# A change to a kernel

A Trainium2 kernel in raw Bass. Each change is traced through the code before it is run; then its result is given, and at the end why.

## The inputs

From the reference program:

~~~python
kernel_name = 'mk_adj_ffn_d4_adj_r2_3319c2'
~~~

The reference program's inputs, by name, type and shape:

~~~text
x: float32 [1354, 128]
adj: float32 [1354, 1354]
L0_gnn_W: float32 [128, 128]
L0_ffn_ln_w: float32 [128]
L0_ffn_ln_b: float32 [128]
L0_ffn_W: float32 [128, 128]
L0_ffn_b: float32 [128]
L1_gnn_W: float32 [128, 128]
L1_gnn_b: float32 [128]
L1_ffn_ln1_w: float32 [128]
L1_ffn_ln2_w: float32 [128]
L1_ffn_wq: float32 [128, 128]
L1_ffn_wk: float32 [64, 128]
L1_ffn_wv: float32 [64, 128]
L1_ffn_wo: float32 [128, 128]
L1_ffn_router_w: float32 [8, 128]
L1_ffn_w1: float32 [8, 341, 128]
L1_ffn_w2: float32 [8, 128, 341]
L1_ffn_w3: float32 [8, 341, 128]
L2_gnn_W: float32 [128]
L2_ffn_router_w1: float32 [128, 64]
L2_ffn_router_b1: float32 [64]
L2_ffn_router_w2: float32 [64, 6]
L2_ffn_router_b2: float32 [6]
L2_ffn_expert_w1: float32 [6, 128, 128]
L2_ffn_expert_b1: float32 [6, 128]
L2_ffn_expert_w2: float32 [6, 128, 128]
L2_ffn_expert_b2: float32 [6, 128]
L2_ffn_expert_w3: float32 [6, 128, 128]
L2_ffn_expert_b3: float32 [6, 128]
L3_gnn_W: float32 [128, 128]
L3_ffn_Wr: float32 [128, 8]
L3_ffn_br: float32 [8]
L3_ffn_W1: float32 [8, 128, 128]
L3_ffn_b1: float32 [8, 128]
L3_ffn_g1: float32 [8, 128]
L3_ffn_be1: float32 [8, 128]
L3_ffn_m1: float32 [8, 128]
L3_ffn_v1: float32 [8, 128]
L3_ffn_W2: float32 [8, 128, 128]
L3_ffn_b2: float32 [8, 128]
L3_ffn_g2: float32 [8, 128]
L3_ffn_be2: float32 [8, 128]
L3_ffn_m2: float32 [8, 128]
L3_ffn_v2: float32 [8, 128]
L3_ffn_Wo: float32 [8, 128, 128]
L3_ffn_bo: float32 [8, 128]
~~~

## The kernel

This version passes the check below. Parts that the changes do not touch are left out, as marked.

~~~python
from contextlib import ExitStack
import numpy as np
import concourse.bass as bass
from concourse import mybir
F32 = mybir.dt.float32
F32R = mybir.dt.float32r
ALU = mybir.AluOpType
ACT = mybir.ActivationFunctionType
AX = mybir.AxisListType
P = 128
T = 1354
NT = -(-T // P)
TP = NT * P
GROUPS = [range(4 * g, min(4 * g + 4, NT)) for g in range(-(-NT // 4))]
NG = len(GROUPS)
WIDTH = [P * len(g) for g in GROUPS]
COLS = [slice(512 * g, 512 * g + WIDTH[g]) for g in range(NG)]
# ... lines 18 to 22 left out
HID = 3 * P
# ... lines 24 to 28 left out
HEADS, KV_HEADS, HD = 4, 2, 32
def tile(buf, t):
    return buf[:, t * P:(t + 1) * P]
# ... lines 32 to 50 left out
def expert_slots(eng, experts, lag, work, after=None):
# ... lines 52 to 57 left out
        if after and n in after:
# ... lines 59 to 67 left out
def build(nc, d, out, adj_lo_dram):
    ctx = ExitStack()
    with ctx:
        def sb(name, shape, dt=F32):
            return ctx.enter_context(nc.sbuf_tensor(name, shape, dt))
        def sem(name):
            return ctx.enter_context(nc.semaphore(name))
# ... lines 75 to 78 left out
        split_hi = sb("split_hi", [P, TP], F32R)
        split_lo = sb("split_lo", [P, TP], F32R)
        R = [sb(f"work{i}", [P, TP]) for i in range(5)]
        ident = sb("ident", [P, P])
        ident_r = sb("ident_r", [P, P], F32R)
        ones = sb("ones", [P, P])
# ... lines 85 to 106 left out
        k_pad = sb("k_pad", [P, 1])
        mxc = sb("mxc", [P, NT * HEADS, NG])
# ... lines 109 to 116 left out
        descend = sb("descend", [P, 8])
        rt = sb("rt", [P, 6, NT])
        w_raw = R[0][:, 0:2 * HID]
        w_hi = [sb(f"w_hi{i}", [P, 2 * HID], F32R) for i in range(2)]
        w_lo = [sb(f"w_lo{i}", [P, 2 * HID], F32R) for i in range(2)]
# ... lines 122 to 127 stand in the diff
        par3 = sb("par3", [P, 4, 8])
        bn = sb("bn", [P, 10, 8])
        r2_w1 = sb("r2_w1", [P, P])
        r2_hi = sb("r2_hi", [P, P], F32R)
        r2_lo = sb("r2_lo", [P, P], F32R)
# ... lines 133 to 153 left out
        PS = [ctx.enter_context(nc.psum_tensor(f"bank{b}", [P, 512], F32)) for b in range(8)]
# ... lines 155 to 159 left out
        s_adj_out = sem("adj_lo_stored")
# ... lines 161 to 196 left out
        s_tt = sem("operand_transposed")
        s_thi = sem("operand_hi_ready")
        s_tlo = sem("operand_lo_ready")
        s_small2 = sem("small2_loaded")
# ... lines 201 to 207 left out
        s_v = sem("v_projected")
        s_vc = sem("v_copied")
        s_qr = sem("q_roped")
        s_qh = sem("q_hi_ready")
        s_ql = sem("q_lo_ready")
        s_kr = sem("k_roped")
        s_kh = sem("k_hi_ready")
        s_kl = sem("k_lo_ready")
        s_stack = sem("qk_stacked")
# ... lines 217 to 219 left out
        s_mt = sem("max_transposed")
        s_mrow = sem("max_rows_placed")
        s_sc = sem("scores_ready")
        s_e = sem("exp_ready")
# ... lines 224 to 229 stand in the diff
        s_lgp = sem("router_product")
        s_lg = sem("logits_shifted")
        s_ex = sem("router_exp")
        s_wgt = sem("expert_weights_ready")
# ... lines 234 to 260 left out
        QS = [adj_lo[:, h, :] for h in range(HEADS)]
        KS = [adj_lo[:, HEADS + v, :] for v in range(KV_HEADS)]
        QH, QL, KHL = (adj_lo[:, HEADS + KV_HEADS + n, :] for n in range(3))
        VA = R[0][:].rearrange("p (t v c) -> p t v c", v=KV_HEADS, c=2 * HD)
# ... lines 265 to 267 left out
        MT = R[4][:, 0:512].rearrange("p (t h c) -> p t h c", h=HEADS, c=HD)
        HB = [[R[1 + j][:, 512 * b:512 * b + 512] for j in range(3)] for b in range(2)]
        SB = [R[4][:, 512 * b:512 * b + 512] for b in range(2)]
        SMALL2 = [(a_w, "a_w"), (a_ln1, "a_ln1"), (a_ln2, "a_ln2"), (a_wo, "a_wo"), (a_router, "a_router"), (mask_f, "mask"),
                  (k_pad, "k_pad"), (descend, "descend"), (par2, "par2"), (bn, "bn"), (r2_w1, "r2_w1"), (r2_b1, "r2_b1"),
                  (r2_w2, "r2_w2"), (r2_b2, "r2_b2"), (r3_w, "r3_w"), (r3_b, "r3_b"), (b3, "b3")]
        def max_pieces(g, h):
            for t in GROUPS[g]:
                for c in range(g + 1):
                    yield t, 512 * c, (512 if c < g else (t - 4 * g + 1) * P), c
# ... lines 278 to 283 stand in the diff
        for g in range(NG):
            for h in range(HEADS):
                ahead = list(max_pieces(g + 1, h)) if g + 1 < NG else []
                steps = list(key_steps(g))
                for n, step in enumerate(steps):
# ... lines 289 to 293 left out
            if g + 1 < NG:
                schedule.append(("rows", g + 1, 0, None))
        block = ctx.enter_context(nc.Block())
        @block.sync
        def _(sp):
            for t, src in ((ident, "ident"), (f0_wt, "f0_wt"), (f0_lnw, "f0_lnw"), (f0_lnb, "f0_lnb"), (f0_b, "f0_b")):
                sp.dma_start(t[:], d[src]).then_inc(s_small, 16)
            sp.dma_start(x[:].rearrange("p (t c) -> p t c", c=P),
                         d["x"].rearrange("(t p) c -> p t c", p=P)).then_inc(s_x, 16)
            for k in range(NT):
                if k >= 4:
                    sp.wait_ge(s_adj_lo, k - 3)
                sp.dma_start(R[k % 4][:], d["adj_t"][k * P:(k + 1) * P, :]).then_inc(s_adj[k % 4], 16)
            for t, src in ((gnn_w, "gnn_w"), (l1_bias, "l1_bias"), (l2_scale, "l2_scale")):
# ... lines 308 to 332 stand in the diff
            sp.wait_ge(s_adj_out, 16)
            sp.wait_ge(s_tt, 2 * NG)
            moe_up(0)
            sp.wait_ge(s_mlo, 1)
            moe_up(1)
            with sp.Fori(0, E1 // 2 - 1) as i:
                for s in range(2):
                    sp.wait_ge(s_mlo, i * 2 + (s + 2))
                    moe_up(i * 2 + (s + 2))
                    sp.wait_ge(s_my, i * 6 + 3 * (s + 1))
                    moe_down(i * 2 + (s + 2), s)
                    sp.dma_start(adj_lo[:, bass.ds(i * 2 + s, 1), :].bitcast(F32), adj_lo_dram[:, bass.ds(i * 2 + s, 1), :]).then_inc(s_reload, 16)
            sp.dma_start(adj_lo[:, E1 - 2:NT, :].bitcast(F32), adj_lo_dram[:, E1 - 2:NT, :]).then_inc(s_reload, 16)
            for n, experts, src in ((0, E2, "l2_w"), (1, E3, "l3_w")):
                sems = s_exp[n]
                loaded = (sems["even_loaded"], sems["odd_loaded"])
                def load(e, s):
                    sp.dma_start(w2[s].rearrange("p (a n) -> p a n", a=1), d[src][:, bass.ds(e, 1), :]).then_inc(loaded[s], 16)
                if n == 0:
                    sp.wait_ge(s_my, NG * E1)
                else:
                    sp.wait_ge(s_exp[0]["product3"], 3 * E2)
                load(0, 0)
                load(1, 1)
                with sp.Fori(0, experts // 2 - 1) as i:
                    for s in range(2):
                        sp.wait_ge(sems["product3"], i * 6 + 3 * (s + 1))
                        load(i * 2 + (s + 2), s)
        @block.tensor
        def _(pe):
            mm = nc.tensor.matmul
            pe.wait_ge(s_consts, 2)
            for k in range(NT):
                pe.wait_ge(s_adj_hi, k + 1)
                pe.wait_ge(s_adj_lo, k + 1)
                for g in range(NG):
                    mm(PS[g][:, 0:WIDTH[g]], ones_r[:], adj_hi[:, k, COLS[g]], start=(k == 0), stop=False)
                    last = mm(PS[g][:, 0:WIDTH[g]], ones_r[:], adj_lo[:, k, COLS[g]], start=False, stop=(k == NT - 1))
            last.then_inc(s_deg_row, 1)
            pe.wait_ge(s_f0_m, 2)
            mm(PS[7][:, 0:P], mean_w[:], f0_m[:], start=True, stop=True)
            mm(PS[7][:, P:2 * P], f0_lnb_b[:], f0_wt[:], start=True, stop=True).then_inc(s_f0_mm, 1)
# ... lines 375 to 397 left out
            def tile_product(k, c, first, end):
                dst = PS[c][:, 0:WIDTH[c]]
# ... lines 400 to 402 left out
            def self_product(k, stop=False):
                dst = tile(PS[k // 4], k % 4)
                mm(dst, tile(split_hi, k), ident_r[:], start=False, stop=False)
                return mm(dst, tile(split_lo, k), ident_r[:], start=False, stop=stop)
            def mix(q, w):
                for g in range(NG):
                    pe.wait_ge(s_aggt, NG * q + g + 1)
                    for t in GROUPS[g]:
                        dst = tile(PS[3 + g], t % 4)
                        if w is None:
                            last = nc.tensor.transpose(dst, tile(R[1], t), ident[:])
                        else:
                            last = mm(dst, tile(R[1], t), gnn_w[:, w, :], start=True, stop=True)
# ... lines 416 to 420 left out
            def slot(place, count, valid):
                if valid(2):
                    g = place(2)
                    pe.wait_ge(s_h2, count(2))
                    for n, t in enumerate(FG[g]):
                        last = nc.tensor.transpose(tile(PS[g], n), tile(R[0], t), ident[:])
                    last.then_inc(s_tr, 1)
                if valid(1):
                    g = place(1)
                    pe.wait_ge(s_ht, count(1))
                    for n, t in enumerate(FG[g]):
                        last = mm(tile(PS[NF + g], n), tile(R[2], t), f0_m[:], start=True, stop=True)
# ... lines 433 to 436 left out
            def transpose_operand(n):
                for g in range(NG):
# ... lines 439 to 441 left out
                    last.then_inc(s_tt, 1)
            def three(dst, a_hi, a_lo, b_hi, b_lo, start=True, stop=True):
                mm(dst, a_hi, b_hi, start=start, stop=False)
                mm(dst, a_hi, b_lo, start=False, stop=False)
                return mm(dst, a_lo, b_hi, start=False, stop=stop)
            transpose_operand(0)
            pe.wait_ge(s_wlo, 1)
            for g in range(NG):
                pe.wait_ge(s_tlo, NG if g == 1 else g + 1)
                if g == 2:
                    pe.wait_ge(s_kr, 1)
                banks = (0, 1, 2) if g == 1 else (3, 4, 5)
                for n, b in enumerate(banks):
                    w = slice(P * n, P * (n + 1))
                    last = three(PS[b][:, 0:WIDTH[g]], a_whi[:, w], a_wlo[:, w], split_hi[:, COLS[g]], split_lo[:, COLS[g]])
                last.then_inc(s_q, 1)
# ... lines 458 to 470 stand in the diff
                pe.wait_ge(s_e, n + 1)
                mm(PS[5 + (g * HEADS + h) % 2][0:2 * HD, o:WIDTH[g]], VA[:, kt, h // 2, :], PT[n % 3][:, 0:WIDTH[g] - o],
                   start=first_key, stop=last_key).then_inc(s_pv, 1)
            for kind, g, h, item in schedule:
                if kind == "max":
# ... lines 476 to 481 stand in the diff
                        last = mm(dst[:, width - P:width], ident_r[:], mask[:, 0:P], start=False, stop=True)
                    last.then_inc(s_mx, 1)
                    n_max += 1
                elif kind == "rows":
                    pe.wait_ge(s_m, g + 1)
                    for t in GROUPS[g]:
                        last = nc.tensor.transpose(tile(PS[7], t % 4), R[4][:, (t % 4) * P:(t % 4 + 1) * P], ident[:])
                    last.then_inc(s_mt, 1)
                elif kind == "key":
# ... lines 491 to 496 stand in the diff
                    diagonal = kt >= 4 * g
                    last = mm(dst[:, 0:WIDTH[g] - o], KS[h // 2][:, kt * P:(kt + 1) * P], QS[h][:, 512 * g + o:512 * g + WIDTH[g]],
                              start=True, stop=not diagonal)
                    if diagonal:
                        last = mm(dst[:, 0:P], ident_r[:], mask[:, P:2 * P], start=False, stop=True)
# ... lines 502 to 511 left out
            for g in range(NG):
                pe.wait_ge(s_y, g + 1)
                if g == 0:
                    pe.wait_ge(s_mxr, n_max)
                for t in GROUPS[g]:
                    last = mm(tile(PS[g], t % 4), tile(YT, t), a_wo[:], start=True, stop=True)
# ... lines 518 to 520 left out
            for t in range(NT):
                last = three(PS[6][:, t * 8:t * 8 + 8], tile(split_hi, t), tile(split_lo, t), a_rhi[:], a_rlo[:])
            last.then_inc(s_lgp, 1)
            def moe(unit):
                up, down = unit(0), unit(-1)
                if up:
# ... lines 527 to 529 left out
                    for j in range(3):
                        wait_count(pe, s_mh, up.n * 3 + (j - 1))
                        for b in (0, 2):
                            w = slice(HID * (b // 2) + P * j, HID * (b // 2) + P * (j + 1))
                            last = three(PS[b + (up.parity + j) % 2][:, 0:WIDTH[g]], w_hi[s][:, w], w_lo[s][:, w], split_hi[:, COLS[g]], split_lo[:, COLS[g]])
# ... lines 535 to 572 left out
            def expert_layer(n, experts):
                sems = s_exp[n]
                def work(unit):
                    one, two, three_ = unit(0), unit(-1), unit(-2)
                    if one:
                        if one.group == 0:
                            pe.wait_ge(sems["w1_lo"], one.expert + 1)
                        three(PS[one.parity][:, 0:WIDTH[one.group]], w_hi[one.slot][:, 0:P], w_lo[one.slot][:, 0:P],
                              split_hi[:, COLS[one.group]], split_lo[:, COLS[one.group]]).then_inc(sems["product1"], 1)
# ... lines 582 to 597 left out
            for g in range(NG):
                three(PS[3 + g][:, 0:WIDTH[g]], r2_hi[:], r2_lo[:], split_hi[:, COLS[g]], split_lo[:, COLS[g]]).then_inc(s_hid, 1)
            for t in range(NT):
                if t % 4 == 0:
                    pe.wait_ge(s_hidc, t // 4 + 1)
                last = mm(PS[6][:, t * 8:t * 8 + E2], R[1][0:64, t * P:(t + 1) * P], r2_w2[0:64, 0:E2], start=True, stop=True)
# ... lines 604 to 610 left out
            for t in range(NT):
                last = three(PS[6][:, t * 8:t * 8 + 8], tile(split_hi, t), tile(split_lo, t), r3_hi[:], r3_lo[:])
# ... lines 613 to 615 left out
        def _(act):
# ... lines 617 to 621 left out
            for k in range(NT):
                act.wait_ge(s_adj[k % 4], 16 * (k // 4 + 1))
                nc.scalar.activation(adj_hi[:, k, :], R[k % 4][:], ACT.Copy).then_inc(s_adj_hi, 1)
            act.wait_ge(s_deg_row, 1)
            for g in range(NG):
                ins = nc.scalar.activation(R[4][0:1, COLS[g]], PS[g][0:1, 0:WIDTH[g]], ACT.Copy)
            ins.then_inc(s_deg_sb, 1)
            def hi_part(n):
                for g in range(NG):
                    act.wait_ge(s_feat, NG * n + g + 1)
                    nc.scalar.activation(split_hi[:, COLS[g]], R[0][:, COLS[g]], ACT.Copy).then_inc(s_hi, 1)
            def copy_aggregate(q):
                for g in range(NG):
                    act.wait_ge(s_agg, NG * q + g + 1)
                    if q == 2:
                        ins = nc.scalar.activation(R[1][:, COLS[g]], PS[g][:, 0:WIDTH[g]], ACT.Identity, scale=l2_scale[:, 0:1])
                    else:
                        ins = nc.scalar.activation(R[1][:, COLS[g]], PS[g][:, 0:WIDTH[g]], ACT.Copy)
                    ins.then_inc(s_aggt, 1)
            hi_part(0)
            copy_aggregate(0)
            for g in range(NG):
                act.wait_ge(s_relu, g + 1)
# ... lines 645 to 650 stand in the diff
                    c = FCOLS[place(3)]
                    act.wait_ge(s_h1, count(3))
                    nc.scalar.activation(R[1][:, c], R[0][:, c], ACT.Sigmoid, scale=1 / GAIN).then_inc(s_sg, 1)
                if valid(4):
                    c = FCOLS[place(4)]
                    act.wait_ge(s_h, count(4))
                    nc.scalar.activation(R[1][:, c], R[0][:, c], ACT.Tanh, scale=1 / GAIN).then_inc(s_t, 1)
                if valid(2):
                    g = place(2)
# ... lines 660 to 665 stand in the diff
                act.wait_ge(s_pre, g + 1)
                nc.scalar.activation(R[2][:, COLS[g]], R[2][:, COLS[g]], ACT.Tanh).then_inc(s_tanh1, 1)
            def squares(n):
                for g in range(NG):
                    if n == 0:
# ... lines 671 to 676 left out
            def operand_hi(n):
                for g in range(NG):
                    act.wait_ge(s_tt, NG * n + g + 1)
                    nc.scalar.activation(split_hi[:, COLS[g]], PS[g][:, 0:WIDTH[g]], ACT.Copy).then_inc(s_thi, 1)
            act.wait_ge(s_small2, 16 * len(SMALL2))
            nc.scalar.activation(a_whi[:], a_w[:], ACT.Copy, scale=a_ln1[:, 0:1])
            nc.scalar.activation(a_rhi[:], a_router[:], ACT.Copy, scale=a_ln2[:, 0:1])
            nc.scalar.activation(r2_hi[:], r2_w1[:], ACT.Copy)
# ... lines 685 to 690 stand in the diff
                act.wait_ge(s_kr, g + 1)
# ... lines 692 to 699 stand in the diff
                act.wait_ge(s_pv, keys_before(g, h) + len(list(key_steps(g))))
                if h == 0 and g > 0:
                    act.wait_ge(s_y, g)
                bank = PS[5 + (g * HEADS + h) % 2]
                nc.scalar.activation(YT[HD * h:HD * (h + 1), COLS[g]], bank[0:HD, 0:WIDTH[g]], ACT.Copy)
                nc.scalar.activation(RL[HD * h:HD * (h + 1), 0:WIDTH[g]], bank[HD:2 * HD, 0:WIDTH[g]], ACT.Copy).then_inc(s_yl, 1)
            for kind, g, h, item in schedule:
                if kind == "head":
# ... lines 708 to 715 stand in the diff
                elif kind == "key":
                    kt, o = item
                    act.wait_ge(s_sc, n_key + 1)
                    if n_key >= 3:
                        act.wait_ge(s_pv, n_key - 2)
                    nc.scalar.activation(PT[n_key % 3][:, 0:WIDTH[g] - o], PS[3 + n_key % 2][:, 0:WIDTH[g] - o], ACT.Exp,
                                         scale=float(HD) ** -0.5).then_inc(s_e, 1)
# ... lines 723 to 732 left out
            def split_moe(s, count):
                act.wait_ge(s_raw, count)
                nc.scalar.activation(w_hi[s][:], w_raw, ACT.Copy, scale=a_ln2[:, 0:1]).then_inc(s_mhi, 1)
            def moe(unit):
# ... lines 737 to 739 left out
                w = WIDTH[up.group]
# ... lines 741 to 752 left out
            def expert_layer(n, experts, after):
                sems = s_exp[n]
                def hidden(layer, u):
                    act.wait_ge(sems[f"product{layer}"], u.n + 1)
                    w = WIDTH[u.group]
# ... lines 758 to 769 left out
            def split_expert(n, s, count):
                sems = s_exp[n]
                act.wait_ge(sems["odd_loaded" if s else "even_loaded"], count)
                nc.scalar.activation(w_hi[s][:, 0:P], w2[s][:, 0:P], ACT.Copy).then_inc(sems["w1_hi"], 1)
            def transposed_weights(n, experts):
                def copy(g):
                    act.wait_ge(s_wt, NG * n + g + 1)
                    nc.scalar.activation(R[3][0:experts, COLS[g]], PS[7][0:experts, 0:WIDTH[g]], ACT.Copy).then_inc(s_wtc, 1)
# ... lines 778 to 780 left out
            for g in range(NG):
                act.wait_ge(s_hid, g + 1)
                nc.scalar.activation(R[1][:, COLS[g]], PS[3 + g][:, 0:WIDTH[g]], ACT.Relu, bias=r2_b1[:, 0:1]).then_inc(s_hidc, 1)
# ... lines 784 to 795 left out
        def _(pool):
# ... lines 797 to 806 left out
            def rstd(n, scale=None):
                for g in range(NG):
                    c = slice(GROUPS[g][0], GROUPS[g][-1] + 1)
# ... lines 810 to 819 left out
                    if isinstance(scale, float):
                        ins = nc.gpsimd.tensor_scalar(rss[:, c], rs[:, c], scale, None, ALU.mult)
                    else:
                        ins = nc.gpsimd.tensor_tensor(rss[:, c], rs[:, c], scale[:, c], ALU.mult)
# ... lines 824 to 826 left out
            for g in range(NG):
                c = slice(GROUPS[g][0], GROUPS[g][-1] + 1)
# ... lines 829 to 832 left out
            def slot(place, count, valid):
                if valid(1):
                    g = place(1)
                    c = slice(FG[g][0], FG[g][-1] + 1)
# ... lines 837 to 846 left out
            def rms(n):
                for g in range(NG):
                    c = slice(GROUPS[g][0], GROUPS[g][-1] + 1)
                    pool.wait_ge(s_sq3, NG * n + g + 1)
                    link(nc.gpsimd.tensor_scalar(ssq[:, c], ssq[:, c], 1 / P, EPS_RMS, ALU.mult, ALU.add))
# ... lines 852 to 857 stand in the diff
                nc.gpsimd.tensor_tensor(bn[:, v, :], bn[:, v, :], power[:, 0:8], ALU.pow).then_inc(s_bnr, 1)
            rms(1)
            rstd(4)
            rstd(5)
            rstd(6, sinv)
            rstd(7)
        @block.vector
        def _(dve):
# ... lines 866 to 873 left out
            def norm_stats(src):
                for g in range(NG):
                    for t in GROUPS[g]:
                        ins = nc.vector.bn_stats(stats[:, t, :], tile(src, t))
# ... lines 878 to 881 left out
            def normalise(dst, n, ready, groups=GROUPS):
                for group in groups:
                    dve.wait_ge(s_rstd, NG * n + group[-1] // 4 + 1)
                    for t in group:
                        ins = nc.vector.tensor_scalar(tile(dst, t), tile(x, t), mv[:, t, 0:1], rss[:, t:t + 1], ALU.subtract, ALU.mult)
                    ins.then_inc(ready, 1)
            def lo_part(n):
                for g in range(NG):
                    dve.wait_ge(s_hi, NG * n + g + 1)
                    nc.vector.tensor_tensor(split_lo[:, COLS[g]], R[0][:, COLS[g]], split_hi[:, COLS[g]].bitcast(F32), ALU.subtract).then_inc(s_lo, 1)
            def operand_lo(n):
                for g in range(NG):
                    dve.wait_ge(s_thi, NG * n + g + 1)
                    nc.vector.tensor_tensor(split_lo[:, COLS[g]], PS[g][:, 0:WIDTH[g]], split_hi[:, COLS[g]].bitcast(F32), ALU.subtract).then_inc(s_tlo, 1)
            def times_rms(n):
                for g in range(NG):
                    dve.wait_ge(s_rms, NG * n + g + 1)
                    for t in GROUPS[g]:
                        ins = nc.vector.tensor_scalar(tile(R[0], t), tile(xn, t), rnorm[:, t:t + 1], None, ALU.mult)
# ... lines 901 to 903 left out
            def softmax_begin(n, experts, bias):
                dve.wait_ge(s_lgp, n + 1)
                src = PS[6][:, 0:NT * 8].rearrange("p (t e) -> p t e", e=8)[:, :, 0:experts]
# ... lines 907 to 919 left out
            def best(onehot, src, experts, value):
                sc = score[:, :, 0:experts]
                link(nc.vector.tensor_reduce(rt[:, value, :], src, AX.X, ALU.max))
                link(nc.vector.tensor_tensor(sc, src, over(rt[:, value, :], experts), ALU.is_equal))
                link(nc.vector.tensor_tensor(sc, sc, descend[:, 0:experts].unsqueeze(1).to_broadcast([P, NT, experts]), ALU.mult))
                link(nc.vector.tensor_reduce(rt[:, 0, :], sc, AX.X, ALU.max))
                link(nc.vector.tensor_tensor(onehot, sc, over(rt[:, 0, :], experts), ALU.is_equal))
            def top2(experts):
                f, s2, l, p = (b[:, :, 0:experts] for b in (first, second, lg, probs))
                best(f, p, experts, 2)
                link(nc.vector.scalar_tensor_tensor(l, f, -2.0, p, ALU.mult, ALU.add))
                best(s2, l, experts, 3)
            def accumulate(dst_bank, s, g):
                for t in GROUPS[g]:
                    ins = nc.vector.scalar_tensor_tensor(tile(x, t), tile(dst_bank, t % 4), wcol[s][:, t:t + 1], tile(x, t), ALU.mult, ALU.add)
                return ins
            def later_layers():
                dve.wait_ge(s_small2, 16 * len(SMALL2))
                dve.wait_ge(s_whi, 1)
                nc.vector.scalar_tensor_tensor(a_wlo[:], a_w[:], a_ln1[:, 0:1], a_whi[:].bitcast(F32), ALU.mult, ALU.subtract).then_inc(s_wlo, 1)
                nc.vector.scalar_tensor_tensor(a_rlo[:], a_router[:], a_ln2[:, 0:1], a_rhi[:].bitcast(F32), ALU.mult, ALU.subtract)
# ... lines 941 to 948 left out
                dve.wait_ge(s_adj_out, 16)
                for g in range(NG):
                    bq, br, bk = (0, 1, 2) if g == 1 else (3, 4, 5)
                    w, c = WIDTH[g], COLS[g]
                    dve.wait_ge(s_q, g + 1)
                    nc.vector.tensor_tensor(R[1][:, c], PS[bq][:, 0:w], R[3][:, c], ALU.mult)
                    link(nc.vector.tensor_tensor(R[2][:, c], PS[br][:, 0:w], R[4][:, c], ALU.mult))
                    nc.vector.tensor_tensor(R[1][:, c], R[1][:, c], R[2][:, c], ALU.add).then_inc(s_qr, 1)
                    nc.vector.tensor_tensor(k_scratch[:, 0:w], PS[bk][0:64, 0:w], R[3][0:64, c], ALU.mult)
                    dve.wait_ge(s_qr, g + 1)
                    link(nc.vector.tensor_tensor(R[2][0:64, c], PS[bk][64:128, 0:w], R[4][64:128, c], ALU.mult))
                    nc.vector.tensor_tensor(R[2][0:64, c], R[2][0:64, c], k_scratch[:, 0:w], ALU.add).then_inc(s_kr, 1)
                    dve.wait_ge(s_qh, g + 1)
# ... lines 962 to 971 stand in the diff
                finished = None
                def divide(g):
                    dve.wait_ge(s_yl, HEADS * (g + 1))
                    link(nc.vector.reciprocal(RL[:, 0:WIDTH[g]], RL[:, 0:WIDTH[g]]))
                    nc.vector.tensor_tensor(YT[:, COLS[g]], YT[:, COLS[g]], RL[:, 0:WIDTH[g]], ALU.mult).then_inc(s_y, 1)
                for kind, g, h, item in schedule:
                    if kind == "max":
                        t, k0, width, c = item
                        dve.wait_ge(s_mx, n_max + 1)
                        nc.vector.tensor_reduce(mxc[:, t * HEADS + h, c:c + 1], PS[n_max % 3][:, 0:width], AX.X, ALU.max).then_inc(s_mxr, 1)
                        n_max += 1
                    elif kind == "rows":
                        n = len(GROUPS[g]) * HEADS
                        dve.wait_ge(s_mxr, n_max)
                        link(nc.vector.tensor_reduce(m_neg[:, 0:n], mxc[:, 4 * g * HEADS:4 * g * HEADS + n, 0:g + 1], AX.X, ALU.max))
                        link(nc.vector.tensor_scalar(m_hi[:, 0:n], m_neg[:, 0:n], -1.0, None, ALU.mult))
# ... lines 988 to 990 left out
                        hi3 = m_hi[:, 0:n].bitcast(F32).rearrange("p (t h) -> p t h", h=HEADS)
                        nc.vector.tensor_copy(MT[:, 0:nt, :, 0], hi3)
                        nc.vector.scalar_tensor_tensor(MT[:, 0:nt, :, 1], m_neg[:, 0:n].rearrange("p (t h) -> p t h", h=HEADS), -1.0, hi3,
                                                       ALU.mult, ALU.subtract).then_inc(s_m, 1)
                    elif kind == "key":
                        continue
                    elif h == HEADS - 1:
# ... lines 998 to 1002 left out
                for g in range(NG):
                    dve.wait_ge(s_wo, g + 1)
                    nc.vector.tensor_tensor(xn[:, COLS[g]], xn[:, COLS[g]], PS[g][:, 0:WIDTH[g]], ALU.add).then_inc(s_x2, 1)
# ... lines 1006 to 1009 left out
                def split_moe(s, count):
                    dve.wait_ge(s_mhi, count)
                    nc.vector.scalar_tensor_tensor(w_lo[s][:], w_raw, a_ln2[:, 0:1], w_hi[s][:].bitcast(F32), ALU.mult, ALU.subtract).then_inc(s_mlo, 1)
                def moe(unit):
                    up, down, ahead = unit(0), unit(-1), unit(NG)
                    if up:
                        w = WIDTH[up.group]
                        for j in range(3):
# ... lines 1018 to 1020 left out
                            nc.vector.tensor_tensor(HB[up.parity][j][:, 0:w], SB[b][:, 0:w], PS[2 + b][:, 0:w], ALU.mult).then_inc(s_mh, 1)
# ... lines 1022 to 1052 left out
                def add_bias_term(n):
                    def add(g):
                        dve.wait_ge(s_exp[n]["accumulated"], g + 2)
                        dve.wait_ge(s_b3, NG * n + g + 1)
                        nc.vector.tensor_tensor(x[:, COLS[g]], x[:, COLS[g]], PS[6][:, 0:WIDTH[g]], ALU.add).then_inc(s_badd, 1)
                        dve.wait_ge(s_badd, NG * n + g + 1)
                    return {3 + g: (lambda g=g: add(g)) for g in range(NG)}
                def split_expert(n, par, e, s):
# ... lines 1061 to 1063 left out
                    nc.vector.tensor_tensor(w_lo[s][:, 0:P], w2[s][:, 0:P], w_hi[s][:, 0:P].bitcast(F32), ALU.subtract).then_inc(sems["w1_lo"], 1)
# ... lines 1065 to 1126 left out
            nc.vector.tensor_copy(ones_r[:], ones[:]).then_inc(s_consts, 1)
            dve.wait_ge(s_small, 5 * 16)
            link(nc.vector.tensor_copy(ident_r[:], ident[:]))
            nc.vector.tensor_scalar(f0_m[:], f0_wt[:], f0_lnw[:, 0:1], None, ALU.mult).then_inc(s_f0_m, 1)
            nc.vector.tensor_scalar(f0_lnb_b[:], f0_lnb_b[:], f0_lnb[:, 0:1], None, ALU.mult).then_inc(s_f0_m, 1)
# ... lines 1132 to 1139 left out
            nc.vector.tensor_scalar(f0_b[:], f0_b[:], GAIN, None, ALU.mult).then_inc(s_f0_w, 1)
# ... lines 1141 to 1160 left out
            def slot(place, count, valid):
# ... lines 1162 to 1175 left out
                if valid(3):
                    c = FCOLS[place(3)]
                    dve.wait_ge(s_sg, count(3))
                    nc.vector.tensor_tensor(R[0][:, c], R[0][:, c], R[1][:, c], ALU.mult).then_inc(s_h2, 1)
# ... lines 1180 to 1201 left out
        def _(sp):
            sp.wait_ge(s_final, 1)
# ... lines 1204 to 1206 left out
            sp.dma_start(out[full * P:T, :], x[0:T - full * P, full * P:]).then_inc(s_out, 16)
            sp.wait_ge(s_out, 32)
def kernel(**inputs):
    import concourse.bacc as bacc
    from concourse.bass_utils import run_bass_kernel_spmd
    a = {k: np.asarray(v) for k, v in inputs.items()}
    f32 = np.float32
    def rep(v):
        return np.broadcast_to(v, (P,) + v.shape)
    adj_t = np.eye(TP, dtype=f32)
    adj_t[:T, :T] = a["adj"].T
    x_pad = np.zeros((TP, P), f32)
    x_pad[:T] = a["x"]
    arrays = {
        "x": x_pad,
        "adj_t": adj_t,
        "ident": np.eye(P, dtype=f32),
# ... lines 1224 to 1227 left out
        "gnn_w": np.stack([a["L0_gnn_W"], a["L1_gnn_W"], a["L3_gnn_W"].T], axis=1),
# ... lines 1229 to 1231 left out
    inv_freq = 1.0 / 10000.0 ** (np.arange(0, HD, 2, dtype=f32) / HD)
    freqs = np.outer(np.arange(TP, dtype=f32), inv_freq).astype(f32)
    emb = np.concatenate([freqs, freqs], axis=-1)
    sign = np.where(np.arange(HD) < HD // 2, -1, 1).astype(f32)[:, None]
    arrays["cos"] = np.tile(np.cos(emb).T, (P // HD, 1)).astype(f32)
    arrays["sin"] = np.tile(np.sin(emb).T * sign, (P // HD, 1)).astype(f32)
    def rotated(w):
        return w.reshape(-1, 2, HD // 2, P)[:, ::-1].reshape(w.shape)
    wq, wk, wv = a["L1_ffn_wq"], a["L1_ffn_wk"], a["L1_ffn_wv"]
    arrays["a_w"] = np.concatenate([wq, rotated(wq), wk, rotated(wk), wv]).T
    arrays["a_ln1"] = a["L1_ffn_ln1_w"][:, None]
    arrays["a_ln2"] = a["L1_ffn_ln2_w"][:, None]
    arrays["a_wo"] = a["L1_ffn_wo"].T
    arrays["a_router"] = a["L1_ffn_router_w"].T
    later = np.triu(np.ones((P, P), bool), 1)
    arrays["mask"] = np.concatenate([np.where(later, MASKED, 0), np.where(later.T, MASKED, 0)], axis=1).astype(f32)
# ... lines 1248 to 1253 stand in the diff
    w13[:, :, 0, :hid] = a["L1_ffn_w1"].transpose(2, 0, 1)
    w13[:, :, 1, :hid] = a["L1_ffn_w3"].transpose(2, 0, 1)
    arrays["moe_w13"] = w13.reshape(P, E1, 2 * HID)
    down = np.zeros((E1, HID, P), f32)
    down[:, :hid] = a["L1_ffn_w2"].transpose(0, 2, 1)
    arrays["moe_w2"] = down.reshape(E1, 3, P, P).transpose(2, 0, 1, 3).reshape(P, E1, HID)
    def layers3(w1, w2, w3):
        return np.concatenate([w.transpose(1, 0, 2) for w in (w1, w2, w3)], axis=2)
    def columns(v, n=8):
        full = np.zeros((P, n), f32)
        full[:, :v.shape[0]] = v.T
        return full
    arrays["l2_w"] = layers3(a["L2_ffn_expert_w1"], a["L2_ffn_expert_w2"], a["L2_ffn_expert_w3"])
    arrays["l3_w"] = layers3(a["L3_ffn_W1"], a["L3_ffn_W2"], a["L3_ffn_Wo"])
    one = np.ones((P, 8), f32)
    arrays["par2"] = np.stack([one, columns(a["L2_ffn_expert_b1"]), one, columns(a["L2_ffn_expert_b2"])], axis=1)
    arrays["bn"] = np.stack([columns(a["L3_ffn_" + k + n]) for n in "12" for k in ("g", "be", "m", "v", "b")], axis=1)
    rw1 = np.zeros((P, P), f32)
    rw1[:, :64] = a["L2_ffn_router_w1"]
    arrays["r2_w1"] = rw1
    rb1 = np.zeros((P, 1), f32)
    rb1[:64, 0] = a["L2_ffn_router_b1"]
    arrays["r2_b1"] = rb1
    rw2 = np.zeros((P, 8), f32)
    rw2[:64, :E2] = a["L2_ffn_router_w2"]
    arrays["r2_w2"] = rw2
    rb2 = np.zeros(8, f32)
    rb2[:E2] = a["L2_ffn_router_b2"]
    arrays["r2_b2"] = rep(rb2)
    arrays["r3_w"] = a["L3_ffn_Wr"]
    arrays["r3_b"] = rep(a["L3_ffn_br"])
    last_bias = np.zeros((8, 2, P), f32)
    last_bias[:E2, 0] = a["L2_ffn_expert_b3"]
    last_bias[:E3, 1] = a["L3_ffn_bo"]
    arrays["b3"] = last_bias
    nc = bacc.Bacc("TRN2", target_bir_lowering=False, num_devices=1)
    sent, d = {}, {}
    for name, v in arrays.items():
        sent[f"in_{name}"] = np.ascontiguousarray(v)
        d[name] = nc.dram_tensor(f"in_{name}", v.shape, F32, kind="ExternalInput").ap()
    out = nc.dram_tensor("out_x", (T, P), F32, kind="ExternalOutput").ap()
    adj_lo_dram = nc.dram_tensor("adj_lo_store", (P, NT, TP), F32).ap()
# ... lines 1296 to 1298 left out
~~~

## The check

Each version is built for the chip and then run in the instruction-level simulator with its race detector on. The run must end, and the outputs must be finite and agree with the reference within bounds. A version can fail by a data race, a semaphore race, a deadlock, NaN or inf, wrong values, a read of memory that it has not written, or a refusal by the build. The simulator fills memory that was never written with NaN and refuses most reads of bytes that still belong to an earlier tile.

## Change 1, to the kernel above

~~~diff
--- before.py
+++ after.py
@@ -122,6 +122,7 @@
         w2_both = sb("w2_both", [P, 2 * HID])
         w2 = [w2_both[:, HID * i:HID * (i + 1)] for i in range(2)]
         k_scratch = w2_both[0:64, :]
+        select_q, select_k = w_hi[0][:], w_lo[0][:, 0:2 * 96]
         wcol = [sb(f"wcol{i}", [P, NT]) for i in range(2)]
         pcol = [sb(f"pcol{i}", [P, 4]) for i in range(2)]
         par2 = sb("par2", [P, 4, 8])
@@ -224,6 +225,10 @@
         s_pv = sem("pv_done")
         s_y = sem("head_output_ready")
         s_badd = sem("bias_terms_added")
+        s_select = sem("selections_loaded")
+        s_selected = sem("selections_rounded")
+        s_pads = sem("pads_ready")
+        s_st3 = sem("stack_product_ready")
         s_yl = sem("head_sums_copied")
         s_wo = sem("attention_projected")
         s_x2 = sem("attention_residual")
@@ -278,6 +283,8 @@
         def key_steps(g):
             for kt in range(GROUPS[g][-1] + 1):
                 yield kt, max(0, kt - 4 * g) * P
+        def stack_bank(g, n):
+            return ((0, 1, 2, 7) if g < 2 else (3, 4, 5, 7))[(6 * (g % 2) + n) % 4]
         def keys_before(g, h):
             return sum(HEADS * len(list(key_steps(b))) for b in range(g)) + h * len(list(key_steps(g)))
         schedule = [("max", 0, h, piece) for h in range(HEADS) for piece in max_pieces(0, h)] + [("rows", 0, 0, None)]
@@ -308,25 +315,19 @@
                 sp.dma_start(t[:], d[src]).then_inc(s_small, 16)
             for t, src in SMALL2:
                 sp.dma_start(t[:], d[src]).then_inc(s_small2, 16)
+            sp.dma_start(w2_both[:], d["select_q"]).then_inc(s_select, 16)
+            sp.wait_ge(s_selected, 1)
+            sp.dma_start(w2_both[:, 0:2 * 96], d["select_k"]).then_inc(s_select, 16)
             sp.wait_ge(s_adj_lo, NT)
             sp.dma_start(adj_lo_dram, adj_lo[:].bitcast(F32)).then_inc(s_adj_out, 16)
             sp.wait_ge(s_ssq, NG)
             sp.dma_start(R[3][:], d["cos"]).then_inc(s_trig, 16)
             sp.dma_start(R[4][:], d["sin"]).then_inc(s_trig, 16)
-            sp.wait_ge(s_ql, NG)
-            sp.wait_ge(s_kl, NG)
-            for h in range(HEADS):
-                rows = slice(HD * h, HD * (h + 1))
-                for part, src in enumerate((QH, QH, QL)):
-                    sp.dma_start(QS[h][HD * part:HD * (part + 1), :].bitcast(F32), src[rows, :].bitcast(F32)).then_inc(s_stack, 16)
-            for v in range(KV_HEADS):
-                for part, first_row in enumerate((0, 64, 0)):
-                    rows = slice(first_row + HD * v, first_row + HD * (v + 1))
-                    sp.dma_start(KS[v][HD * part:HD * (part + 1), :].bitcast(F32), KHL[rows, :].bitcast(F32)).then_inc(s_stack, 16)
             def moe_up(e):
                 sp.dma_start(w_raw.rearrange("p (a n) -> p a n", a=1), d["moe_w13"][:, bass.ds(e, 1), :]).then_inc(s_raw, 16)
             def moe_down(e, s):
                 sp.dma_start(w2[s].rearrange("p (a n) -> p a n", a=1), d["moe_w2"][:, bass.ds(e, 1), :]).then_inc(s_w2[s], 16)
+            sp.wait_ge(s_kl, NG)
             moe_down(0, 0)
             moe_down(1, 1)
             sp.wait_ge(s_y, NG)
@@ -458,13 +459,30 @@
                 if g == 2:
                     pe.wait_ge(s_vc, 1)
                 for t in GROUPS[g]:
-                    last = three(PS[6 + g % 2][:, (t % 4) * 64:(t % 4 + 1) * 64], tile(split_hi, t), tile(split_lo, t),
+                    last = three(PS[6][:, (t % 4 + g % 2 * 4) * 64:(t % 4 + g % 2 * 4 + 1) * 64], tile(split_hi, t), tile(split_lo, t),
                                  a_whi[:, 384:448], a_wlo[:, 384:448])
                 last.then_inc(s_v, 1)
-            pe.wait_ge(s_stack, 18 * 16)
-            pe.wait_ge(s_kr, NG)
-            pe.wait_ge(s_vc, NG)
+            pe.wait_ge(s_selected, 2)
+            pe.wait_ge(s_kr, 2)
+            for g in range(NG):
+                pe.wait_ge(s_kr, g + 1)
+                pe.wait_ge(s_ql, g + 1)
+                for n in range(HEADS + KV_HEADS):
+                    if n == HEADS:
+                        pe.wait_ge(s_kl, g + 1)
+                    before = (HEADS + KV_HEADS) * g + n - (4 if g < 2 or n >= 4 else 6)
+                    if before >= 0:
+                        pe.wait_ge(s_stack, before + 1)
+                    dst = PS[stack_bank(g, n)][0:96, 0:WIDTH[g]]
+                    if n < HEADS:
+                        mm(dst, select_q[:, 96 * n:96 * (n + 1)], QH[:, COLS[g]], start=True, stop=False)
+                        last = mm(dst, select_q[:, 96 * (HEADS + n):96 * (HEADS + n + 1)], QL[:, COLS[g]], start=False, stop=True)
+                    else:
+                        last = mm(dst, select_k[:, 96 * (n - HEADS):96 * (n - HEADS + 1)], KHL[:, COLS[g]], start=True, stop=True)
+                    last.then_inc(s_st3, 1)
+            pe.wait_ge(s_stack, 2 * (HEADS + KV_HEADS))
             n_max = n_key = n_head = 0
+            max_0 = HEADS * len(list(max_pieces(0, 0)))
             pending = []
             def values(n, g, h, step, first_key, last_key):
                 kt, o = step
@@ -476,6 +494,8 @@
                     t, k0, width, c = item
                     if n_max >= 3:
                         pe.wait_ge(s_mxr, n_max - 2)
+                    if n_max == max_0:
+                        pe.wait_ge(s_stack, NG * (HEADS + KV_HEADS))
                     dst = PS[n_max % 3]
                     last = mm(dst[:, 0:width], QS[h][0:96, t * P:(t + 1) * P], KS[h // 2][0:96, k0:k0 + width], start=True, stop=c < g)
                     if c == g:
@@ -491,6 +511,9 @@
                     kt, o = item
                     if kt == 0 and h == 0:
                         pe.wait_ge(s_mrow, g + 1)
+                        pe.wait_ge(s_stack, NG * (HEADS + KV_HEADS))
+                        pe.wait_ge(s_vc, NG)
+                        pe.wait_ge(s_pads, 1 + KV_HEADS)
                     if n_key >= 2:
                         pe.wait_ge(s_e, n_key - 1)
                     dst = PS[3 + n_key % 2]
@@ -645,6 +668,8 @@
                 for t in GROUPS[g]:
                     ins = nc.scalar.activation(tile(R[3], t), tile(R[2], t), ACT.Square, accum_out=ssq[:, t:t + 1])
                 ins.then_inc(s_ssq, 1)
+            act.wait_ge(s_select, 16)
+            nc.scalar.activation(select_q, w2_both[:], ACT.Copy).then_inc(s_selected, 1)
             nc.scalar.preload_act_table(ACT.Sigmoid)
             def slot(place, count, valid):
                 if valid(3):
@@ -660,6 +685,8 @@
                     act.wait_ge(s_tr, count(2))
                     nc.scalar.activation(R[2][:, FCOLS[g]], PS[g][:, 0:P * len(FG[g])], ACT.Copy).then_inc(s_ht, 1)
             recurrent_slots(act, slot)
+            act.wait_ge(s_select, 32)
+            nc.scalar.activation(select_k, w2_both[:, 0:2 * 96], ACT.Copy).then_inc(s_selected, 1)
             hi_part(1)
             copy_aggregate(1)
             for g in range(NG):
@@ -685,6 +712,11 @@
             nc.scalar.activation(r3_hi[:], r3_w[:], ACT.Copy).then_inc(s_whi, 1)
             squares(0)
             operand_hi(0)
+            def copy_stacks(g):
+                w = WIDTH[g]
+                for n, dst in enumerate(QS + KS):
+                    act.wait_ge(s_st3, (HEADS + KV_HEADS) * g + n + 1)
+                    nc.scalar.activation(dst[0:96, COLS[g]], PS[stack_bank(g, n)][0:96, 0:w], ACT.Copy).then_inc(s_stack, 1)
             for g in range(NG):
                 act.wait_ge(s_qr, g + 1)
                 nc.scalar.activation(QH[:, COLS[g]], R[1][:, COLS[g]], ACT.Copy).then_inc(s_qh, 1)
@@ -692,8 +724,13 @@
                 nc.scalar.activation(KHL[0:64, COLS[g]], R[2][0:64, COLS[g]], ACT.Copy).then_inc(s_kh, 1)
                 act.wait_ge(s_v, g + 1)
                 n = len(GROUPS[g])
+                half = 256 * (g % 2)
                 nc.scalar.activation(VA[:, 4 * g:4 * g + n, :, 0:HD],
-                                     PS[6 + g % 2][:, 0:64 * n].rearrange("p (t v c) -> p t v c", v=KV_HEADS, c=HD), ACT.Copy).then_inc(s_vc, 1)
+                                     PS[6][:, half:half + 64 * n].rearrange("p (t v c) -> p t v c", v=KV_HEADS, c=HD), ACT.Copy).then_inc(s_vc, 1)
+                if g > 1:
+                    copy_stacks(g - 2)
+            copy_stacks(NG - 2)
+            copy_stacks(NG - 1)
             n_key = 0
             finished = None
             def copy_head(g, h):
@@ -708,8 +745,6 @@
                     finished = (g, h)
                 elif kind == "rows":
                     act.wait_ge(s_mt, g + 1)
-                    if g == 0:
-                        act.wait_ge(s_stack, 18 * 16)
                     for hh in range(HEADS):
                         ins = nc.scalar.activation(QS[hh][96:128, COLS[g]], PS[7][HD * hh:HD * (hh + 1), 0:WIDTH[g]], ACT.Copy)
                     ins.then_inc(s_mrow, 1)
@@ -852,6 +887,15 @@
                     nc.gpsimd.tensor_tensor(rnorm[:, c], ssq[:, c], power[:, c], ALU.pow).then_inc(s_rms, 1)
             rstd(3)
             rms(0)
+            pool.wait_ge(s_tt, NG)
+            nc.gpsimd.memset(VA[:, :, :, HD:2 * HD], 1.0).then_inc(s_pads, 1)
+            pool.wait_ge(s_pads, 1)
+            pool.wait_ge(s_small2, 16 * len(SMALL2))
+            pool.wait_ge(s_adj_out, 16)
+            for v in range(KV_HEADS):
+                nc.gpsimd.tensor_scalar(KS[v][96:128, :], ones[96:128, 0:1].to_broadcast([32, TP]), k_pad[96:128, 0:1], None,
+                                        ALU.mult).then_inc(s_pads, 1)
+                pool.wait_ge(s_pads, v + 2)
             pool.wait_ge(s_small2, 16 * len(SMALL2))
             for v in (3, 8):
                 link(nc.gpsimd.tensor_scalar(bn[:, v, :], bn[:, v, :], EPS_BN, None, ALU.add))
@@ -962,10 +1006,6 @@
                     nc.vector.tensor_tensor(QL[:, c], R[1][:, c], QH[:, c].bitcast(F32), ALU.subtract).then_inc(s_ql, 1)
                     dve.wait_ge(s_kh, g + 1)
                     nc.vector.tensor_tensor(KHL[64:128, c], R[2][0:64, c], KHL[0:64, c].bitcast(F32), ALU.subtract).then_inc(s_kl, 1)
-                for v in range(KV_HEADS):
-                    nc.vector.tensor_scalar(KS[v][96:128, :], ones[96:128, 0:1].to_broadcast([32, TP]), k_pad[96:128, 0:1], None, ALU.mult)
-                dve.wait_ge(s_tt, NG)
-                nc.vector.memset(VA[:, :, :, HD:2 * HD], 1.0)
                 dve.wait_ge(s_kl, NG)
                 link(nc.vector.memset(R[4][:, 0:512], 0.0))
                 n_max = 0
@@ -1248,6 +1288,18 @@
     pad_rows = np.zeros((P, 1), f32)
     pad_rows[96:98] = 1
     arrays["k_pad"] = pad_rows
+    select_q = np.zeros((P, 2 * HEADS, 96), f32)
+    select_k = np.zeros((P, KV_HEADS, 96), f32)
+    lane = np.arange(HD)
+    for h in range(HEADS):
+        select_q[HD * h + lane, h, lane] = 1
+        select_q[HD * h + lane, h, HD + lane] = 1
+        select_q[HD * h + lane, HEADS + h, 2 * HD + lane] = 1
+    for v in range(KV_HEADS):
+        for part, first_row in enumerate((0, 64, 0)):
+            select_k[first_row + HD * v + lane, v, HD * part + lane] = 1
+    arrays["select_q"] = select_q.reshape(P, -1)
+    arrays["select_k"] = select_k.reshape(P, -1)
     arrays["descend"] = rep(np.arange(8, 0, -1).astype(f32))
     hid = a["L1_ffn_w1"].shape[1]
     w13 = np.zeros((P, E1, 2, HID), f32)
~~~

### Trace

1. The hunks, in order.
 - `select_q, select_k` alias `w_hi[0]` (768 columns) and `w_lo[0][:, 0:192]`.
 - Semaphores `s_select`, `s_selected`, `s_pads` and `s_st3` are added.
 - `stack_bank(g, n)` picks PSUM banks from (0,1,2,7) or (3,4,5,7).
 - SP loads two selections through `w2_both`; the 18 stacking DMAs go, and with them the `s_ql` wait. The `s_kl` wait moves ahead of `moe_down`.
 - PE puts V of odd groups into bank 6, columns 256:512, instead of bank 7. It then runs 18 selection products, waiting on `s_stack`.
 - Further PE waits come at `n_max == max_0` and at the first key of each group.
 - ACT rounds the selections, reads V by `half`, runs `copy_stacks`, and loses its `s_stack` wait in "rows".
 - Pool takes over the pad rows and the VA ones from DVE.
 - The host builds the selection matrices.

2. Constants: T = 1354 gives NT = 11, TP = 1408, NG = 3 and WIDTH = 512, 512, 384. The width of `select_q` is 2·4·96 = 768 = 2·HID, which fits; `select_k` is 192 wide. No SBUF is added on chip.

3. Selection loading. SP sends `select_q` (s_select 16), ACT waits for 16, copies and increments `s_selected` to 1; only then does SP send `select_k`. Could one semaphore serving two DMAs be met early? No, because `sp.wait_ge(s_selected, 1)` keeps the second from being in flight with the first, and ACT waits for 32. Could SP be stuck? ACT reaches its copy after the `s_ssq` loop; SP's printed transfers for layer 0 are already issued by then, and its later trig loads waited on `s_ssq` anyway. No cycle shows.

4. `w2_both` reuse: DVE's `k_scratch` write follows `s_q`, which needs `s_tlo`, which needs `s_thi`, and ACT issues that after reading `select_k`. ScalarE is strict FIFO per the Trainium skill's PSUM page. `moe_down` now follows `s_kl` = 3, after the last `k_scratch` read. These bytes are ordered.

5. Operands: `mm(dst, select_q[:, 96n:...], QH[:, COLS[g]])` has K = 128, M = 96 and N at most 512, all one bank wide. Stationary and moving operands are F32R tensors written by rounding copies. Host indices: head h selects rows 32h..32h+31 into parts 0 and 1 from QH and part 2 from QL; K uses first rows 0, 64, 0. This reproduces the removed DMA layout.

6. V in bank 6. PE writes group 1's V into columns 256:512 with no `s_vc` wait (the wait is under `if g == 2`). ACT reads columns 0:256 of the same bank after `s_v` 1. Does anything order them? PE for g = 1 waits only on `s_tlo` = 3, which precedes ACT's V copy. The bytes are disjoint, but bank and quadrants are equal, and the Trainium skill's PSUM page says such a pair collides even on disjoint columns. Likewise g = 2 waits for `s_vc` 1, not 2, while ACT may still read group 1's half. This is a possible bank conflict; whether the checker flags disjoint bytes is not shown.

7. Stack banks by running index i = 6g + n.
 - g = 0: i = 0..5 use banks 0, 1, 2, 7, 0, 1.
 - g = 1: (6 + n) % 4 gives i = 6..11 banks 2, 7, 0, 1, 2, 7.
 - g = 2: i = 12..17 use banks 3, 4, 5, 7, 3, 4.

8. Waits for g = 0 and 1: `before = i - 4`. For i = 4, before = 0, bank 0 was used by i = 0: right. For i = 6, before = 2, bank 2 by i = 2: right. For i = 11, before = 7, bank 7 by i = 7: right. Banks 0..2 are free of the RoPE reads through `pe.wait_ge(s_kr, 2)`.

9. Waits for g = 2. For n = 0..3, the expression `(4 if g < 2 or n >= 4 else 6)` gives 6, so i = 12, 13, 14, 15 wait for `s_stack` ≥ 7, 8, 9, 10. Banks 3, 4, 5 were last read by DVE and are covered by `s_kr` = 3. Bank 7 at i = 15 was last filled at i = 11 (g = 1, n = 5), whose copy by ACT raises `s_stack` to 12. Is `s_stack` ≥ 10 enough? It says only that i = 9 has been copied; ACT still has i = 10 (bank 2) and i = 11 (bank 7) ahead.

10. Does another wait cover i = 15? PE at g = 2 also has `s_kr` 3 and `s_ql` 3. Neither depends on ACT beyond `s_qh` 3, issued before `copy_stacks(0)`. The `s_kl` 3 wait comes at n = 4, after i = 15, and is also earlier than `copy_stacks(1)` on ACT. So no edge runs from ACT's read of i = 11 to PE's write of i = 15. PE is held behind the copies: at `s_stack` = 10 it may start with `start=True` on PS[7][0:96, 0:384], while ACT is on copy 10. ACT then reads PS[7][0:96, 0:512] for KS[1], group 1, overlapping the same bytes.

11. Could PE be slow enough to avoid it? That would not create an order; a detector of unordered accesses still sees it, and the wait count releases PE roughly two copies early. If it went undetected, KS[1] columns 512:896 would hold Q data.

12. Bank 7 again in "rows" for g = 0. PE waits `s_stack` ≥ 12 before the max pieces and `s_m` ≥ 1 before transposing into PS[7]. i = 15 is copied at `s_stack` = 16. The waits for 18 stand at `n_max == max_0` (16 pieces, met only in later max work) and at the first key, both after the rows of g = 0. The first 16 max pieces need only DVE. Hence this write too is unordered with ACT's read of i = 15.

13. Deadlock check: ACT reaches `copy_stacks(0)` after `s_v` 3, and PE signals that before any selection product; PE at i = 4 waits for ACT's first copy, which needs only `s_st3` = 1. The chain advances.

14. Pool: the VA ones follow `s_tt` = 3, when R[0] has been transposed; ACT's V copies use other columns 0:HD. KS rows 96:128 follow `s_adj_out`. PE waits `s_pads` = 3 before the keys. Writers and reader are ordered.

15. Ranking: the bank 7 reuse at i = 15, released two copies early, is unordered on every schedule and overlaps in bytes; the rows case is a second instance, and bank 6 may be flagged earlier as a bank conflict. All are of one kind, so a data race is forecast.

Verdict before the run: it fails with a data race (chance of passing: 4 in 100).

### Result

The version failed with a data race.

~~~text
PsumBankConflict: PSUM bank conflict (core 0): Activation READ(bank6) and the earlier PE WRITE(bank6) both use PSUM bank 6, partitions 0-31, and nothing orders them: the earlier instruction is PE instruction #1056 and engine Activation is only synchronized with PE instructions through #1035.
Prior Instruction I-768 :  PE Matmult out=[dt.float32@bank6_set+448:[[512, 128], [1, 64]]] in=[dt.float32r@a_whi_set+384:[[448, 128], [1, 64]], dt.float32r@split_lo_set+896:[[1408, 128], [1, 128]]] start_tensor_calc=False stop_tensor_calc=True tile_size=(128, 128) tile_position=(0, 0)  update:S[v_projected]++1
Current Instruction I-3273 : ACT Activation wait:S[v_projected]>=1 out=[dt.float32@work0_set:[[1408, 128], [64, 8], [1, 32]]] in=[dt.float32@bank6_set:[[512, 128], [1, 256]], 0, 1, 0] func=ActivationFunctionType.Copy  update:S[v_copied]++1
~~~

## Trying a fix

Step 6 found this. I-768 writes `bank6_set+448` for group 1; I-3273, the group 0 copy, waits only for `v_projected` 1, which orders PE through #1035, not #1056. Waiting for `s_vc` ≥ g cures it; steps 9 and 12's bank 7 reuses are mended too.

~~~diff
--- before.py
+++ after.py
@@ -457,6 +457,6 @@
                     last = three(PS[b][:, 0:WIDTH[g]], a_whi[:, w], a_wlo[:, w], split_hi[:, COLS[g]], split_lo[:, COLS[g]])
                 last.then_inc(s_q, 1)
-                if g == 2:
-                    pe.wait_ge(s_vc, 1)
+                if g > 0:
+                    pe.wait_ge(s_vc, g)
                 for t in GROUPS[g]:
                     last = three(PS[6][:, (t % 4 + g % 2 * 4) * 64:(t % 4 + g % 2 * 4 + 1) * 64], tile(split_hi, t), tile(split_lo, t),
@@ -471,5 +471,5 @@
                     if n == HEADS:
                         pe.wait_ge(s_kl, g + 1)
-                    before = (HEADS + KV_HEADS) * g + n - (4 if g < 2 or n >= 4 else 6)
+                    before = (HEADS + KV_HEADS) * g + n - (4 if g < 2 or n >= 3 else 6)
                     if before >= 0:
                         pe.wait_ge(s_stack, before + 1)
@@ -504,4 +504,5 @@
                     n_max += 1
                 elif kind == "rows":
+                    pe.wait_ge(s_stack, NG * (HEADS + KV_HEADS))
                     pe.wait_ge(s_m, g + 1)
                     for t in GROUPS[g]:
~~~

Every V group now enters bank 6 after ACT has read the previous one. Product 15 waits for 12 copies, and the row transposes for all 18. No cycle shows: the V copy of group g - 1, and the `s_qr` and `s_kr` signals from DVE that it stands behind, need from PE only earlier signals, and `copy_stacks` precedes ACT's schedule. The remaining risk is a hidden fault in left-out lines or in Pool's moved writes. Chance of passing: 85 in 100.

The patched version passed the check.

The run confirms that the reported bank 6 conflict is gone; the patched version was not run on a chip. It cures the fault. No run tested the two bank 7 hunks alone. Given up is PE writing a group's V while ACT reads the previous one, so the two halves no longer gain anything. The rows need 16 copies and wait for 18. Odd groups could go to bank 7 instead, with `s_vc` ≥ 2 before the stack products.

## Why change 1 failed

The rule that decides the case is the checker's: two engines' accesses to one PSUM bank and the same partitions need an order, whatever their columns. The Trainium skill's PSUM page agrees: guard by bank × quadrant, not by address.

Before the change, odd groups' V stood in bank 7, so adjacent groups used different banks, and group 2 re-entered bank 6 only after `s_vc` ≥ 1.

A chip would be harmed if the two accesses overlap in time: that page measures a TensorE write against a ScalarE read as a collision even on disjoint columns. Not run here.

The trace in hindsight. The forecast before the first run was right, and step 6 decided it.

Step 6's "This is a possible bank conflict" is too weak: no wait orders the pair on any schedule. Its doubt about disjoint bytes is settled; the checker flags the bank.

Step 15 puts bank 7 in front, but bank 6 was reported.

Step 5 calls all the operands products of rounding copies. `QL` and rows 64:128 of `KHL` are written by DVE's subtractions instead; this does not touch the verdict.

Steps 9 and 10 recount correctly: i = 15 needs `s_stack` ≥ 12 and waited for 10. The patched version waits for 12 there (15 − 4 + 1). Step 12's rows hazard is also closed there, by a wait for 18 before each group's row transposes. Neither was reported, so no run shows either of them.

To carry over. When a change packs two groups' results into column halves of one PSUM bank on the same partitions, check that each TensorE write into either half is ordered against the other engine's read of the other half, since disjoint columns do not separate them.
